# A change to a kernel

A Trainium2 kernel in raw Bass. Each change is traced through the code before it is run; then its result is given, and at the end why.

## The inputs

The reference program's inputs, by name, type and shape:

~~~text
x: float32 [6250, 128]
src: int32 [200000]
dst: int32 [200000]
edge_type_32: int32 [200000]
edge_weight: float32 [200000]
edge_weight1: float32 [200000, 1]
L0_gnn_W1: float32 [128, 256]
L0_gnn_b1: float32 [128]
L0_gnn_W2: float32 [128, 256]
L0_gnn_b2: float32 [128]
L1_gnn_weight: float32 [8, 128, 128]
L1_gnn_w_comp: float32 [32, 8]
L1_gnn_bias_param: float32 [128]
~~~

## The kernel

This version passes the check below. Parts that the changes do not touch are left out, as marked.

~~~python
import numpy as np
import concourse.bass as bass
from concourse import mybir
from contextlib import ExitStack
P = 128
N, E, D = 6250, 200000, 128
RELS, BASES = 32, 8
NBLK = -(-N // P)
NPAD = NBLK * P
NFULL = N // P
NREST = N - NFULL * P
HI = NPAD // P
TBLK = 13
TILES = 1568
# ... lines 15 to 23 left out
BATCH = 16
RING1 = 32
BY_ACT = 8
BY_POOL = 5
ON_DVE = BATCH - BY_POOL
ROW_GROUPS = [range(0, 5), range(5, 11), range(11, 18), range(18, 25)]
BY_SIGN = ROW_GROUPS[2][0]
SPAN = 8
STEP_TILES = 13
UNIT_TILES = 7
PARTS_OF_STEP = [(0, UNIT_TILES), (UNIT_TILES, STEP_TILES)]
HELD_UNITS = 5
HELD = HELD_UNITS * UNIT_TILES
BASIS = BASES * SPAN
REGION = 346
CLASSES = 7
CLASS_BLOCKS = NBLK // CLASSES
CLASS_TILES = 52
PER = 4
ROUNDS_SORTED = CLASS_TILES // PER
GROUPS = CLASSES * ROUNDS_SORTED
SLOTS = CLASSES * CLASS_TILES * P
PAD_RUN = SLOTS // P // 2
WIDE = 42
WIDE_BASIS = BASES * WIDE
STEPS = (TILES - REGION) // STEP_TILES
# ... lines 50 to 59 left out
CHUNKS = []
for first, sizes, bank0 in PASSES:
# ... lines 62 to 71 left out
OUT_CHUNKS = [(at, min(OUT_BLOCKS, NBLK - at)) for at in range(0, NBLK, OUT_BLOCKS)]
BLOCK_TILES = E // N
LATEST = 20
EARLIEST = LATEST + 2 * STEP_TILES - 2
NODES_SORTED = REGION * P * N // E
# ... lines 77 to 83 stand in the diff
    return max(AHEAD_S * r - EARLY_S, 0) // P
def group_of(i):
    return i % CLASSES * ROUNDS_SORTED + i // CLASSES
def ended_in(b):
    if b == NBLK - 1:
        return STEPS - 1
    return -(-(BLOCK_TILES * (b + 1) + LATEST - REGION) // STEP_TILES) - 1
EVENTS = [(ended_in(b), "gathered", b) for b in range(FIRST_G, NBLK)]
# ... lines 92 to 98 left out
def consumed(n):
    step, ring, b = EVENTS[n]
    return "kept" if in_both(b) and ring == "gathered" else "joined" if in_both(b) else "rectified"
def reused(n):
    step, ring, b = EVENTS[n]
    return b + RING_BLOCKS <= (NBLK - 1 if ring == "gathered" else LAST_S)
def wraps(n):
    step, ring, b = EVENTS[n]
# ... lines 107 to 109 left out
def events_to(step, what):
    return len([n for n, event in enumerate(EVENTS) if event[0] <= step and what(n)])
CHUNK_DONE = [max(EVENTS[n][0] for n in range(len(EVENTS)) if EVENTS[n][2] // OUT_BLOCKS == c) + 1 for c in range(len(OUT_CHUNKS))]
OUT_ORDER = sorted(range(len(OUT_CHUNKS)), key=lambda c: (CHUNK_DONE[c], c))
OUT_AT = []
for c in OUT_ORDER:
    OUT_AT.append(max(CHUNK_DONE[c], OUT_AT[-1] + 3 if OUT_AT and CHUNK_DONE[c] < STEPS - 2 else CHUNK_DONE[c]))
BLOCK_ORDER = [n for n in range(len(EVENTS)) if consumed(n) != "kept"]
def rectified_through(c):
    return len([n for n in BLOCK_ORDER if n <= max(m for m in BLOCK_ORDER if EVENTS[m][2] // OUT_BLOCKS == c)])
UNITS = []
for step in range(STEPS):
    if step == 0:
        UNITS.append((0, "turn", 0))
    UNITS.append((step, "tile", 0))
    if step < GROUPS:
        UNITS += [(step, "wide", i) for i in range(PER)]
# ... lines 127 to 132 stand in the diff
    return 2 * k + min(k, TYPED)
def scatter_after(t):
    return FIRST_SCATTER + t * 8 // 11
def rows_until(half):
    return sum(PARTS_OF_STEP[n % 2][1] - PARTS_OF_STEP[n % 2][0] for n in range(half % HELD_UNITS, half + 1, HELD_UNITS))
def groups_to(step):
    return min(step + 1, GROUPS)
def marked_to(step):
    return 2 * (step + 1) + groups_to(step)
# ... lines 142 to 156 left out
RING = 16
# ... lines 158 to 161 left out
def regular(nc, flag, x, src, dst, etype, w, w1, lin1, b1, lin2, b2, Wrel, wcomp, brel, out):
    with ExitStack() as ctx:
        def sb(name, shape, dt=F32):
            return ctx.enter_context(nc.sbuf_tensor(name, shape, dt))
        def sem(name):
            return nc.alloc_semaphore(name=name)
# ... lines 168 to 176 left out
        XT = sb("XT", [P, NPAD])
# ... lines 178 to 182 left out
        ident = sb("ident", [P, P])
        ident_h = sb("ident_h", [P, P], F16)
        ones = sb("ones", [P, P])
# ... lines 186 to 194 left out
        rel_of = sb("rel_of", [P, 2])
# ... lines 196 to 244 left out
        RELT = [cut(19328, 512), h1_flat[:, 5632:6144]]
        ETB = [cut(20864 + j * 512, 512).bitcast(I32) for j in range(2)]
        G = cut(0, HELD * D).rearrange("p (t c) -> p t c", c=D)
# ... lines 248 to 250 left out
        C2 = [cut(10880 + j * PER * WIDE_BASIS, PER * WIDE_BASIS).rearrange("p (t b j) -> p t b j", b=BASES, j=WIDE) for j in range(2)]
        HALF_ST2 = CLASS_BLOCKS * PER * P // 2
        ST2 = [h1_flat[:, j * HALF_ST2:(j + 1) * HALF_ST2].bitcast(BF16).rearrange("p (k e) -> p k e", e=PER * P) for j in range(2)]
        GT = [unused[:, j * 512:(j + 1) * 512] for j in range(2)]
        G2 = [cut(17280 + j * PER * D, PER * D).rearrange("p (t c) -> p t c", c=D) for j in range(2)]
        HR2 = [h1_flat[:, 3584 + j * 512:4096 + j * 512] for j in range(2)]
        HY2 = [h1_flat[:, 4608 + j * 512:5120 + j * 512] for j in range(2)]
        HR_SORTED, HR_MIXED = cut(20352, 512), cut(19840, 512)
        PLACE = XT[:, 5368:5368 + STEP_TILES * SPAN].rearrange("p (t j) -> p t j", j=SPAN)
        ETB2 = [XT[:, 5504 + j * 64:5568 + j * 64].bitcast(F16) for j in range(2)]
        RELT2 = [XT[:, 5632 + j * P:5760 + j * P] for j in range(2)]
# ... lines 262 to 287 left out
        def bank(b, n=512, off=0):
            return PS[:, b * 512 + off:b * 512 + off + n]
# ... lines 290 to 350 left out
        s_y = sem("residual_added")
# ... lines 352 to 360 left out
        s_low = sem("x1_low_parts_made")
        s_zero = sem("rings_zeroed")
# ... lines 363 to 368 stand in the diff
        s_c = sem("matrix_made")
        s_gath = [sem(f"nodes_gathered{j}") for j in range(HELD_UNITS)]
        s_u = sem("basis_sums_made")
        s_turned = sem("sources_turned_copied")
        s_bp = sem("blocks_multiplied")
        s_addg = sem("gathered_sums_added")
        s_adds = sem("sorted_sums_added")
        s_freed = sem("ring_blocks_zeroed")
        s_kept = sem("gathered_parts_kept")
# ... lines 378 to 384 stand in the diff
        s_r4 = sem("region_records_made")
        s_memb = sem("members_marked")
# ... lines 387 to 421 left out
        def messages_of(c):
            if OUT_CHUNKS[c][0] > LAST_S:
                return HR2[c % 2]
            return HR_MIXED if sum(OUT_CHUNKS[c]) > LAST_S + 1 else HR_SORTED
        def ring_block(ring, b):
            at = b % RING_BLOCKS * P
            return (SUMS_G if ring == "gathered" else SUMS_S)[:, :, at:at + P]
# ... lines 429 to 435 stand in the diff
        def _(sp):
            NATDi, NATD2i = NATD.bitcast(I32), NATD2.bitcast(I32)
# ... lines 438 to 464 left out
            for k in range(4):
                sp.dma_start(wcd[k * RELS:(k + 1) * RELS, k, :], wcomp).then_inc(s_small, 16)
# ... lines 467 to 493 left out
            def types_spread(s):
# ... lines 495 to 499 left out
                if s >= 2:
                    sp.wait_ge(s_rel, marked_to(s - 2))
                if s < GROUPS:
                    first = group_of(s) * PER * P
                    for c in range(PER):
                        sp.dma_start(ETB2[s % 2][c * RELS:(c + 1) * RELS, :], bass.AP(srel_d.tensor, first + c * P, [[0, RELS], [1, P]])).then_inc(s_etb2[s % 2], 16)
                for t in range(4):
# ... lines 507 to 509 left out
                    sp.dma_start(to[:, 0:n, :], bass.AP(etype.tensor, tile * P, [[0, RELS], [4 * P, n], [1, P]])).then_inc(s_etb[s % 2], 16)
                    if t + 4 * n < STEP_TILES and tile + 4 * n == WHOLE:
                        sp.dma_start(to[:, n, 0:HALF_TILE], bass.AP(etype.tensor, WHOLE * P, [[0, RELS], [1, HALF_TILE]])).then_inc(s_etb[s % 2], 16)
# ... lines 513 to 516 left out
            def stored(m):
                at, nb = OUT_CHUNKS[OUT_ORDER[m]]
                sp.wait_ge(s_ln, len(CHUNKS) + m + 1)
                if at + nb <= NFULL:
                    sp.dma_start(rows(out, at, nb), HY2[m % 2][:, 0:nb * P].rearrange("p (b c) -> p b c", c=D)).then_inc(s_out[m % 2], 16)
                else:
                    sp.dma_start(out[NFULL * P:N, :], HY2[m % 2][0:NREST, 0:D]).then_inc(s_out[m % 2], 16)
# ... lines 524 to 531 left out
            def residual_loaded(m):
# ... lines 533 to 539 left out
                sp.dma_start(in_blocks(HY2[m % 2], nb), rows(x1_d, at, nb)).then_inc(s_resid[m % 2], 16)
            kept = loaded = 0
# ... lines 542 to 559 left out
        def _(pool):
# ... lines 561 to 567 left out
            nc.gpsimd.memset(ident[:], 1.0).then_inc(s_ident, 1)
# ... lines 569 to 631 left out
            kept = 0
# ... lines 633 to 652 left out
            for t in range(REGION, TILES):
                step, j = divmod(t - REGION, STEP_TILES)
                n, i = 2 * step + j // UNIT_TILES, j % UNIT_TILES
                if i == 0 and n >= HELD_UNITS:
                    half = n - HELD_UNITS
# ... lines 658 to 661 left out
        def _(act):
            act.wait_ge(s_heads, TBLK)
            for b in range(4):
                n = min(512, TBLK * P - b * 512)
                nc.scalar.activation(HEADS[:, b * 512:b * 512 + n], bank(b, n), ACT.Copy).then_inc(s_headc, 1)
            act.wait_ge(s_natw, 48)
            nc.scalar.activation(REC_of[:, 2, :], NATW.rearrange("p k c -> p (k c)"), ACT.Copy).then_inc(s_recw, 1)
# ... lines 669 to 677 left out
            for area in (NATS, NATE[:, 0:TYPED, :]):
                nc.scalar.activation(area, area.bitcast(I32), ACT.Copy).then_inc(s_natf, 1)
            act.wait_ge(s_wt, 1)
            nc.scalar.activation(WT_sb[:].rearrange("p a b -> p (a b)"), bank(7), ACT.Copy).then_inc(s_wtc, 1)
            def copied(k):
                n = windows_in(k)
                act.wait_ge(s_kt, k + 1)
                for j, t in enumerate((K1T, K2T, WWT)):
                    nc.scalar.activation(t[:, k * P:k * P + n], bank(6 + k % 2, n, j * P), ACT.Copy).then_inc(s_ktc, 1)
            def tiles(k):
                n = min(P, TILES - k * P)
                act.wait_ge(s_nt, k + 1)
                for j, t in ((0, SRC), (2, ET), (3, NORM)):
# ... lines 691 to 693 left out
                    nc.scalar.activation(t[:, k * P:k * P + m], bank(5, m, j * P), ACT.Copy).then_inc(s_ntc, 1)
            def weighted(n, q):
                if q == 0:
                    act.wait_ge(s_hot, n + 1)
                for i in (range(0, 4), range(4, BY_ACT))[q]:
                    v, r = n * BATCH + i, n % 2 * BATCH + i
                    nc.scalar.activation(S1[:, r, :], S1[:, r, :], ACT.Copy, scale=WWT[:, v:v + 1]).then_inc(s_wa, 1)
# ... lines 701 to 703 left out
            for k in range(WBLK):
                if k + 1 < WBLK:
                    copied(k + 1)
                for i in range(windows_in(k) // GROUP):
# ... lines 708 to 714 left out
                    nc.scalar.activation(ST[0:M1, n % 3, q * GROUP * P:(q + 1) * GROUP * P],
                                         PS[0:M1, q * GROUP * P:(q + 1) * GROUP * P], ACT.Copy).then_inc(s_ev, 1)
                    if i == 4 and k < TBLK:
                        tiles(k)
            def x_copied(c):
                n = min(4, NBLK - 4 * c) * P
                act.wait_ge(s_xt, c + 1)
                nc.scalar.activation(XT[:, c * 512:c * 512 + n], bank(7, n), ACT.Copy).then_inc(s_xtc, 1)
            for a, t in enumerate((SRC, LOC, ET, NORM)):
# ... lines 724 to 728 left out
                nc.scalar.activation(R4[:, :, a], t[:, 0:REGION], ACT.Copy).then_inc(s_r4, 1)
# ... lines 730 to 732 left out
            for h in PARTS:
                n = min(P, REGION - h * P)
                nc.scalar.activation(TOTALS[0:n, :, h], bank(7, CLASSES, 256 + h * CLASSES)[0:n, :], ACT.Copy).then_inc(s_totc, 1)
            for c, (at, nb, b) in enumerate(CHUNKS):
                n = nb * P
                act.wait_ge(s_hT, c + 1)
                nc.scalar.activation(XT[:, cols(at, nb)], bank(7, n), ACT.Relu, bias=bcol[:, 0:1]).then_inc(s_h1T, 1)
# ... lines 740 to 742 left out
                nc.scalar.activation(H1[:, at:at + nb, :].rearrange("p a b -> p (a b)"), bank(b, n), ACT.Copy).then_inc(s_h1, 1)
            def sorted_copied():
                act.wait_ge(s_tab2, 1)
                n = GROUPS * PER
                for t, at in ((LOC2, bank(7, n)), (NORM2, bank(0, n))):
                    nc.scalar.activation(t, at.rearrange("p (c q) -> p q c", c=PER), ACT.Copy).then_inc(s_sortcp, 1)
            def hidden(c):
# ... lines 750 to 753 left out
                nc.scalar.activation(HR[h][:, 0:n], bank(turned_bank(c), n), ACT.Relu, bias=bcol[:, 2:3]).then_inc(s_relu, 1)
            def squares(c):
# ... lines 756 to 758 left out
                for j in range(nb):
                    nc.scalar.activation(SQ[:, j * P:(j + 1) * P], bank(b, P, j * P), ACT.Square, accum_out=st[:, h, 0, j:j + 1]).then_inc(s_sq, 1)
                act.wait_ge(s_sq, at + nb)
                nc.scalar.activation(st[:, h, 1, 0:nb], st[:, h, 0, 0:nb], ACT.Sqrt).then_inc(s_nrm, 1)
            def deviation(c):
                nb, h = CHUNKS[c][1], c % 2
                act.wait_ge(s_var, c + 1)
                nc.scalar.activation(st[:, h, 3, 0:nb], mv[:, h, 0:nb, 1], ACT.Sqrt, bias=eps_ln[:, 0:1]).then_inc(s_std, 1)
            def applied(c):
# ... lines 768 to 770 left out
                for j in range(nb):
                    made = made_in(c)[:, j * P:(j + 1) * P]
                    last = nc.scalar.activation(made, made, ACT.Identity, scale=st[:, h, 4, j:j + 1], bias=st[:, h, 5, j:j + 1])
                last.then_inc(s_ln, 1)
            def halved(c):
                at, nb, b = CHUNKS[c]
                act.wait_ge(s_ln, c + 1)
                nc.scalar.activation(XS[:, at:at + nb, 0, :], in_blocks(made_in(c), nb), ACT.Copy).then_inc(s_high, 1)
                act.wait_ge(s_left, c + 1)
                nc.scalar.activation(XS[:, at:at + nb, 1, :], in_blocks(left_in(c), nb), ACT.Copy).then_inc(s_mid, 1)
            for p in range(4):
# ... lines 782 to 796 left out
                    if c < KEPT_CHUNK:
                        halved(c)
# ... lines 799 to 804 stand in the diff
                    act.wait_ge(s_c, 2 * (s - 1))
                    act.wait_ge(s_c2, groups_to(s - 2))
                n = (STEP_TILES + (PER if s < GROUPS else 0)) * BASES
                nc.scalar.activation(COEF[s % 2][:, 0:n], bank(7, n), ACT.Copy).then_inc(s_coefc, 1)
            def sources_copied(i):
                act.wait_ge(s_gs, i + 1)
                if i >= 2:
                    act.wait_ge(s_u, UNIT[i - 2, "turn", 0] + 1)
                nc.scalar.activation(GT[i % 2], bank(2), ACT.Copy).then_inc(s_gc, 1)
            def turned_copied(i):
                n = UNIT[i, "turn", 0]
# ... lines 816 to 822 stand in the diff
                if consumed(n) == "kept":
                    nc.scalar.activation(kept_part(b), product_at(), ACT.Copy).then_inc(s_kept, 1)
                else:
# ... lines 826 to 832 stand in the diff
                        nc.scalar.activation(to, kept_part(b), ACT.Relu, bias=bcol[:, 1:2]).then_inc(s_act, 1)
                    else:
                        nc.scalar.activation(to, product_at(), ACT.Relu, bias=bcol[:, 1:2]).then_inc(s_act, 1)
                if reused(n):
                    width = P + (SPAN if ring == "gathered" else WIDE) * wraps(n)
                    at = b % RING_BLOCKS * P
                    sums = (SUMS_G if ring == "gathered" else SUMS_S)[:, :, at:at + width]
                    nc.scalar.activation(sums, zero[:, 0:1].unsqueeze(2).to_broadcast([P, BASES, width]), ACT.Copy).then_inc(s_freed, 1)
            def rooted(m):
                at, nb = OUT_CHUNKS[OUT_ORDER[m]]
                h = m % 2
# ... lines 844 to 853 stand in the diff
                    halved(KEPT_CHUNK + s)
                for n in events_in(s - 1):
                    block_taken(n)
                for m in range(len(OUT_ORDER)):
                    if OUT_AT[m] == s - 1:
                        rooted(m)
                if s + 2 < GROUPS:
                    sources_copied(s + 2)
                if s + 2 < STEPS:
# ... lines 863 to 868 stand in the diff
            pe.wait_ge(s_ident, 2)
            for k in range(TBLK):
                pe.wait_ge(s_diag, k + 1)
                nc.tensor.matmul(bank(k // 4, P, k % 4 * P), ones[:], DIAG[:, k, :], start=True, stop=True).then_inc(s_heads, 1)
            pe.wait_ge(s_iota, 1)
            nc.tensor.matmul(bank(4, P), ident[:], iota[:], start=True, stop=True).then_inc(s_num, 1)
            pe.wait_ge(s_small, N_SMALL)
            for j in range(4):
                last = nc.tensor.transpose(bank(7, P, j * P), wtmp[:, j, :], ident[:])
# ... lines 878 to 932 left out
            def weight_sums(c):
# ... lines 934 to 941 left out
                nc.tensor.matmul(bank(7, nb * P), ones[:], ACC[p % 2][:, off:off + nb * P], start=True, stop=True).then_inc(s_rs, 1)
# ... lines 943 to 986 left out
            def sorted_transposed():
                pe.wait_ge(s_locn, 1)
                pe.wait_ge(s_sorted, 16)
                pe.wait_ge(s_y, PASS_CHUNKS[3][0])
# ... lines 991 to 995 left out
                nc.tensor.matmul(bank(7, 1, 500), ones[:], bad[:, 12:13], start=True, stop=True).then_inc(s_sortt, 1)
            for l in range(2):
                for p, (at, sizes, bank0) in enumerate(PASSES):
                    before = (l, p - 1) if p else (l - 1, 3)
                    for k in range(NBLK):
                        n = (l * 4 + p) * NBLK + k
                        pe.wait_ge(s_ld[n % 4], 16 * (n // 4 + 1))
                        if k == 0 and l * 4 + p >= 2:
# ... lines 1004 to 1006 left out
                            else:
                                pe.wait_ge(s_y, done - len(CHUNKS))
# ... lines 1009 to 1026 left out
                        if before[0] >= 0:
# ... lines 1028 to 1030 left out
                            if k % 4 == 0 and 1 <= k // 4 <= len(todo):
                                linear(before[0], todo[k // 4 - 1])
                            if k % 4 == 3 and 1 <= k // 4 <= len(todo):
                                turned(before[0], todo[k // 4 - 1])
# ... lines 1035 to 1038 left out
                    linear(1, c + 1)
                turned(1, c)
            def coefficients(s):
# ... lines 1042 to 1047 stand in the diff
                for q in range(-(-STEP_TILES // 4)):
                    k = min(4, STEP_TILES - 4 * q)
                    last = nc.tensor.matmul(bank(7, k * BASES, q * 4 * BASES), RELT[s % 2][0:k * RELS, q * P:(q + 1) * P],
                                            wcd[0:k * RELS, 0:k, :].rearrange("p a b -> p (a b)"), start=True, stop=True)
                last.then_inc(s_coef, 1)
            def sources(i, part):
# ... lines 1054 to 1057 left out
                first = group_of(i) // ROUNDS_SORTED * CLASS_BLOCKS
                begin, end = SOURCE_PARTS[part]
                pe.wait_ge(s_low, CHUNK_OF[first + end - 1] + 1)
                for j in range(begin, end):
                    for a, rows_part in enumerate((XS[:, first + j, 0, :], XS[:, first + j, 1, :], LOW[:, first + j, :])):
                        last = nc.tensor.matmul(bank(2), rows_part, ST2[i % 2][:, j, :],
                                                start=(j == 0 and a == 0), stop=(j == CLASS_BLOCKS - 1 and a == 2))
# ... lines 1065 to 1078 stand in the diff
                half = 2 * s + i
                pe.wait_ge(s_c, half + 1)
# ... lines 1081 to 1087 stand in the diff
                n = UNIT[i, "turn", 0]
# ... lines 1089 to 1113 stand in the diff
            def result_transposed(m):
# ... lines 1115 to 1124 stand in the diff
            coefficients(1)
            for i in range(2):
                for part in range(len(SOURCE_PARTS)):
# ... lines 1128 to 1131 left out
            for s in range(OUT_AT[-1] + 1):
                if s < STEPS:
# ... lines 1134 to 1158 left out
        def _(dve):
            n_chain = [0]
            def link(ins):
                n_chain[0] += 1
                ins.then_inc(s_dve, 1)
                dve.wait_ge(s_dve, n_chain[0])
            nc.vector.memset(ones[:], 1.0).then_inc(s_const, 1)
# ... lines 1166 to 1171 left out
            for k in range(TBLK):
                nc.vector.tensor_scalar(DIAG[:, k, :], ident[:], hc[:, k:k + 1], None, ALU.mult).then_inc(s_diag, 1)
# ... lines 1174 to 1242 left out
            def batch(n):
                if n >= 2:
                    dve.wait_ge(s_bmm, (n - 1) * BATCH // GROUP)
                first = n % 2 * BATCH
                part, whole, rest = slice(first, first + ON_DVE), slice(first, first + BATCH), slice(first + BY_ACT, first + ON_DVE)
                nc.vector.tensor_tensor(S1[:, part, :], bank(4, M1).unsqueeze(1).to_broadcast([P, ON_DVE, M1]),
                                        each(K1T, n)[:, 0:ON_DVE, :].to_broadcast([P, ON_DVE, M1]), ALU.is_equal).then_inc(s_hot, 1)
                nc.vector.tensor_tensor(S2[:, whole, :], bank(4, P).unsqueeze(1).to_broadcast([P, BATCH, P]),
                                        each(K2T, n).to_broadcast([P, BATCH, P]), ALU.is_equal).then_inc(s_s2, 1)
# ... lines 1252 to 1314 left out
                nc.vector.tensor_tensor(SLOT, POS, SPILT, ALU.add).then_inc(s_pos, 1)
            def wide_places():
# ... lines 1317 to 1322 stand in the diff
                link(nc.vector.scalar_tensor_tensor(begun[:, 0:1], base_of[:, CLASSES - 1:CLASSES], -float(ROUNDS_SORTED), NODE[:, 0:1], ALU.mult, ALU.add))
                link(nc.vector.tensor_scalar(begun[:, 0:1], begun[:, 0:1], float(AHEAD_S), -float(EARLY_S), ALU.mult, ALU.add))
# ... lines 1325 to 1327 left out
                link(nc.vector.tensor_scalar(begun[:, 3:4], begun[:, 2:3], float(RING_NODES - WIDE), None, ALU.add))
# ... lines 1329 to 1353 left out
            def stats(h, nb, count, to, by_act=False):
# ... lines 1355 to 1364 left out
                for j in range(nb):
                    made = to[:, j * P:(j + 1) * P]
                    link(nc.vector.tensor_scalar(made, made, mv[:, h, j, 0:1], st[:, h, 4, j:j + 1], ALU.subtract, ALU.mult))
                dve.sem_inc(s_ln, 1)
            def finished(c):
# ... lines 1370 to 1378 left out
                dve.sem_inc(s_y, 1)
# ... lines 1380 to 1420 left out
                return t.unsqueeze(2).to_broadcast([P, k, n])
            def numbers(k, n):
# ... lines 1423 to 1438 stand in the diff
                link(nc.vector.tensor_tensor(PLACE, numbers(STEP_TILES, SPAN), spread(of_step(LOC, s), STEP_TILES, SPAN), ALU.is_equal))
                nc.vector.tensor_tensor(PLACE, PLACE, spread(of_step(NORM, s), STEP_TILES, SPAN), ALU.mult).then_inc(s_place, 1)
                dve.wait_ge(s_place, s + 1)
                dve.wait_ge(s_coefc, s + 1)
                coef = COEF[s % 2][:, 0:STEP_TILES * BASES].rearrange("p (t b) -> p t b", b=BASES)
                if s >= 2:
                    dve.wait_ge(s_u, UNIT[s - 2, "tile", 1] + 1)
                for first, end in PARTS_OF_STEP:
                    ks, n = slice(first, end), end - first
                    nc.vector.tensor_tensor(C[s % 2][:, ks, :, :], coef[:, ks, :].unsqueeze(3).to_broadcast([P, n, BASES, SPAN]),
                                            PLACE[:, ks, :].unsqueeze(2).to_broadcast([P, n, BASES, SPAN]), ALU.mult).then_inc(s_c, 1)
            def wide_matrix(i):
# ... lines 1451 to 1455 left out
                if i >= 2:
                    dve.wait_ge(s_u, UNIT[i - 2, "wide", PER - 1] + 1)
                dve.wait_ge(s_coefc, i + 1)
                coef = COEF[i % 2][:, STEP_TILES * BASES:(STEP_TILES + PER) * BASES].rearrange("p (t b) -> p t b", b=BASES)
                nc.vector.tensor_tensor(C2[i % 2], coef.unsqueeze(3).to_broadcast([P, PER, BASES, WIDE]),
                                        PLACE2.unsqueeze(2).to_broadcast([P, PER, BASES, WIDE]), ALU.mult).then_inc(s_c2, 1)
# ... lines 1462 to 1472 left out
            def tile_heads(s, i):
                first, end = PARTS_OF_STEP[i]
                return heads_loaded(table[0:1, REGION + s * STEP_TILES + first:REGION + s * STEP_TILES + end])
            def tile_added(s, i, j, base):
                n = UNIT[s, "tile", i]
                if j == 0:
                    dve.wait_ge(s_u, n + 1)
                count = added_tiles(s, i) - PARTS_OF_STEP[i][1] + PARTS_OF_STEP[i][0] + j
# ... lines 1481 to 1487 stand in the diff
                count = added_wide(i, c) - 1
# ... lines 1489 to 1495 stand in the diff
                step, ring, b = EVENTS[n]
                before = [m for m in events_in(step) if m < n and EVENTS[m][1] == ring and wraps(m)]
                if ring == "gathered":
                    dve.wait_ge(s_addg, added_after(step - 1, ring) + STEP_TILES + len(before))
                    nc.vector.tensor_tensor(SUMS_G[:, :, 0:SPAN], SUMS_G[:, :, 0:SPAN], SUMS_G[:, :, RING_NODES:RING_G], ALU.add).then_inc(s_addg, 1)
                else:
                    dve.wait_ge(s_adds, added_after(step - 1, ring) + PER + len(before))
                    nc.vector.tensor_tensor(SUMS_S[:, :, 0:WIDE], SUMS_S[:, :, 0:WIDE], SUMS_S[:, :, RING_NODES:RING_S], ALU.add).then_inc(s_adds, 1)
            def joined(n):
                step, ring, b = EVENTS[n]
                dve.wait_ge(s_bp, n + 1)
                dve.wait_ge(s_kept, b - FIRST_G + 1)
                nc.vector.tensor_tensor(kept_part(b), kept_part(b), product_at(), ALU.add).then_inc(s_join, 1)
# ... lines 1509 to 1517 stand in the diff
                for j in range(nb):
                    link(nc.vector.bn_aggr(mv[:, h, j, :], bn[:, h, j, :]))
                dve.sem_inc(s_var, 1)
            def normalized(m):
                at, nb = OUT_CHUNKS[OUT_ORDER[m]]
# ... lines 1523 to 1525 left out
                for j in range(nb):
                    made = HY2[h][:, j * P:(j + 1) * P]
                    link(nc.vector.tensor_scalar(made, made, mv[:, h, j, 0:1], st[:, h, 4, j:j + 1], ALU.subtract, ALU.mult))
# ... lines 1529 to 1544 stand in the diff
                if s < STEPS:
                    for j, base in enumerate(first):
# ... lines 1547 to 1554 stand in the diff
                if s < GROUPS:
                    wide_added(s, 0, wide[0])
                    wide_added(s, 1, wide[1])
                if s + 1 < GROUPS:
                    wide_matrix(s + 1)
                for n in events_in(s - 1):
                    if consumed(n) == "joined":
                        joined(n)
                for m in range(len(OUT_ORDER)):
                    if OUT_AT[m] == s - 2:
                        normalized(m)
                if s < STEPS:
# ... lines 1567 to 1569 left out
                    if s < GROUPS:
                        wide_added(s, 2, wide[2])
                        wide_added(s, 3, wide[3])
                    for j, base in enumerate(rest):
                        tile_added(s, 1, j, base)
                for n in events_in(s):
                    if wraps(n):
                        wrapped(n)
# ... lines 1578 to 1586 stand in the diff
    return not (isinstance(count, int) and count == 0)
def rounds(eng, n, step):
# ... lines 1589 to 1605 left out
        self.wide = self.bins + 1
# ... lines 1607 to 1619 left out
def general(nc, flag, x, src, dst, etype, w, w1, lin1, b1, lin2, b2, Wrel, wcomp, brel, out):
    with ExitStack() as ctx:
        def sb(name, shape, dt=F32):
            return ctx.enter_context(nc.sbuf_tensor("general_" + name, shape, dt))
        def sem(name):
            return ctx.enter_context(nc.semaphore("general_" + name))
# ... lines 1626 to 1639 left out
        G = sb("G", [P, RING, D + 1])
        sel = sb("sel", [P, RING, P])
        ident = sb("ident", [P, P])
# ... lines 1643 to 1645 left out
        ones = sb("ones", [P, P], F16)
# ... lines 1647 to 1672 left out
        bias = sb("bias", [1, 2, D])
# ... lines 1674 to 1702 left out
        def bank(b, n=512, off=0):
            return PS[:, b * 512 + off:b * 512 + off + n]
# ... lines 1705 to 1796 left out
                sp.dma_start(S[0][:, 0:RING, :], by_tile[:, 0:RING, :]).then_inc(srt[0]["first"], 16)
# ... lines 1798 to 1875 left out
        def _(act):
            with irregular(act):
# ... lines 1878 to 1969 left out
                def relations(i):
                    act.wait_ge(d["relT"], i + 1)
                    nc.scalar.activation(relT.rearrange("p a b -> p (a b)"), bank(0), ACT.Copy).then_inc(d["relTc"], 1)
# ... lines 1973 to 2007 left out
        def _(pe):
            with irregular(pe):
# ... lines 2010 to 2125 left out
                def relations(i):
                    pe.wait_ge(d["rel"], i + 1)
                    for q in range(4):
                        last = nc.tensor.matmul(bank(0, P, q * P), rel[:, q * QUART:(q + 1) * QUART, :].rearrange("p a b -> p (a b)"), ident_h[:], start=True, stop=True)
                    last.then_inc(d["relT"], 1)
# ... lines 2131 to 2173 left out
        def _(dve):
            with irregular(dve):
                n_chain = [0]
                def link(ins):
                    n_chain[0] += 1
                    ins.then_inc(s_dve, 1)
                    dve.wait_ge(s_dve, n_chain[0])
# ... lines 2181 to 2216 left out
                def starts(s):
                    st, d, L = SORTS[s], srt[s], SORTS[s].lanes
                    tiles, incl, ones_r, first = (tot[:, j, 0:st.bins] for j in range(4))
# ... lines 2220 to 2396 left out
                                nc.vector.tensor_tensor(a, a, sums(t), ALU.add).then_inc(d["add"][q], 1)
# ... lines 2398 to 2448 left out
                def relations(i):
                    dve.wait_ge(d["rec"][0], i + (1 + R0[2]))
                    nc.vector.tensor_tensor(rel, numbers(RELS), spread(rringf[:, :, 3], RELS), ALU.is_equal).then_inc(d["rel"], 1)
# ... lines 2452 to 2478 left out
                        nc.vector.tensor_tensor(a, a, bank(6 + t // HALF, DWIN, t % HALF * DWIN), ALU.add).then_inc(d["add"][q], 1)
# ... lines 2480 to 2490 left out
                def joined(i):
# ... lines 2492 to 2529 left out
~~~

## The check

Each version is built for the chip and then run in the instruction-level simulator with its race detector on. The run must end, and the outputs must be finite and agree with the reference within bounds. A version can fail by a data race, a semaphore race, a deadlock, NaN or inf, wrong values, a read of memory that it has not written, or a refusal by the build. The simulator fills memory that was never written with NaN and refuses most reads of bytes that still belong to an earlier tile.

## Change 1, to the kernel above

~~~diff
--- before.py
+++ after.py
@@ -77,7 +77,8 @@
 FIRST_G = (NODES_SORTED - 64) // P
 LAST_S = (NODES_SORTED + 64) // P
 AHEAD_S, EARLY_S = 112, 116
-UNIT_BANKS = [0, 1, 5, 6]
+UNIT_BANKS = [0, 1, 3, 4, 5, 6]
+RING_BANKS = len(UNIT_BANKS)
 KEPT_CHUNK = 10
 SOURCE_PARTS = [(0, 3), (3, 5), (5, CLASS_BLOCKS)]
 def sorted_begun(r):
@@ -127,6 +128,8 @@
     UNITS.append((step, "tile", 1))
     if step + 1 < GROUPS:
         UNITS.append((step + 1, "turn", 0))
+    UNITS += [(step, "result", m) for m in range(len(OUT_AT)) if OUT_AT[m] == step]
+UNITS += [(step, "result", m) for step in range(STEPS, OUT_AT[-1] + 1) for m in range(len(OUT_AT)) if OUT_AT[m] == step]
 UNIT = {u: n for n, u in enumerate(UNITS)}
 TYPED = -(-REGION // P)
 def copies_to(k):
@@ -363,6 +366,7 @@
         s_rel = sem("relations_marked")
         s_etb = [sem(f"types_spread{j}") for j in range(2)]
         s_etb2 = [sem(f"sorted_types_spread{j}") for j in range(2)]
+        s_apart = sem("relations_apart")
         s_coef = sem("coefficients_multiplied")
         s_coefc = sem("coefficients_copied")
         s_place = sem("places_scaled")
@@ -378,7 +382,6 @@
         s_join = sem("parts_joined")
         s_act = sem("messages_rectified")
         s_resid = [sem(f"residual_loaded{j}") for j in range(2)]
-        s_ft = sem("messages_transposed")
         s_out = [sem(f"out_stored{j}") for j in range(2)]
         s_sortc = sem("sort_constants_made")
         s_pad = sem("slots_padded")
@@ -429,7 +432,7 @@
         def kept_part(b):
             return KEPT[:, (b - FIRST_G) * P:(b - FIRST_G + 1) * P]
         def product_at():
-            return bank(4, P)
+            return bank(7, P, 256)
         def in_blocks(t, nb):
             return t[:, 0:nb * P].rearrange("p (k c) -> p k c", c=D)
         @block.sync
@@ -799,6 +802,21 @@
                 if p == 2:
                     sorted_copied()
             nch = len(CHUNKS)
+            def relations(s):
+                if s >= 2:
+                    act.wait_ge(s_coef, s - 1)
+                full, last = STEP_TILES // 4 * P, STEP_TILES % 4 * RELS
+                act.wait_ge(s_etb[s % 2], 64 * (s // 2 + 1) + (16 if s == STEPS - 1 else 0))
+                nc.scalar.activation(RELT[s % 2][:, 0:full], ETB[s % 2][:, 0:full], ACT.Square, bias=rel_of[:, 0:1]).then_inc(s_apart, 1)
+                nc.scalar.activation(RELT[s % 2][0:last, full:full + P], ETB[s % 2][0:last, full:full + P], ACT.Square, bias=rel_of[0:last, 0:1]).then_inc(s_apart, 1)
+                if s < GROUPS:
+                    act.wait_ge(s_etb2[s % 2], 16 * PER * (s // 2 + 1))
+                    nc.scalar.activation(RELT2[s % 2], ETB2[s % 2], ACT.Square, bias=rel_of[:, 0:1]).then_inc(s_apart, 1)
+                act.wait_ge(s_apart, marked_to(s))
+                nc.scalar.activation(RELT[s % 2][:, 0:full], RELT[s % 2][:, 0:full], ACT.Relu, scale=-1.0, bias=ones[:, 0:1]).then_inc(s_rel, 1)
+                nc.scalar.activation(RELT[s % 2][0:last, full:full + P], RELT[s % 2][0:last, full:full + P], ACT.Relu, scale=-1.0, bias=ones[0:last, 0:1]).then_inc(s_rel, 1)
+                if s < GROUPS:
+                    nc.scalar.activation(RELT2[s % 2], RELT2[s % 2], ACT.Relu, scale=-1.0, bias=ones[:, 0:1]).then_inc(s_rel, 1)
             def coefficients_copied(s):
                 act.wait_ge(s_coef, s + 1)
                 if s >= 2:
@@ -816,7 +834,7 @@
                 act.wait_ge(s_u, n + 1)
                 if i >= 2:
                     act.wait_ge(s_u, UNIT[i - 2, "wide", PER - 1] + 1)
-                nc.scalar.activation(G2[i % 2].rearrange("p t c -> p (t c)"), bank(UNIT_BANKS[n % 4]), ACT.Copy).then_inc(s_turned, 1)
+                nc.scalar.activation(G2[i % 2].rearrange("p t c -> p (t c)"), bank(UNIT_BANKS[n % RING_BANKS]), ACT.Copy).then_inc(s_turned, 1)
             def block_taken(n):
                 step, ring, b = EVENTS[n]
                 act.wait_ge(s_bp, n + 1)
@@ -826,7 +844,8 @@
                     c = b // OUT_BLOCKS
                     earlier = [o for o in range(len(OUT_CHUNKS)) if o < c and messages_of(o) is messages_of(c)]
                     if earlier:
-                        act.wait_ge(s_ft, OUT_ORDER.index(earlier[-1]) + 1)
+                        m = OUT_ORDER.index(earlier[-1])
+                        act.wait_ge(s_u, UNIT[OUT_AT[m], "result", m] + 1)
                     to = messages_of(c)[:, b % OUT_BLOCKS * P:(b % OUT_BLOCKS + 1) * P]
                     if consumed(n) == "joined":
                         act.wait_ge(s_join, b - FIRST_G + 1)
@@ -844,10 +863,13 @@
                 act.wait_ge(s_var, nch + m + 1)
                 nc.scalar.activation(st[:, h, 3, 0:nb], mv[:, h, 0:nb, 1], ACT.Sqrt, bias=eps_ln[:, 0:1]).then_inc(s_std, 1)
             act.wait_ge(s_const, 4)
+            relations(0)
+            relations(1)
             coefficients_copied(0)
             coefficients_copied(1)
             sources_copied(0)
             turned_copied(0)
+            relations(2)
             sources_copied(1)
             for s in range(OUT_AT[-1] + 3):
                 if KEPT_CHUNK + s < len(CHUNKS):
@@ -863,6 +885,8 @@
                     coefficients_copied(s + 2)
                 if s + 1 < GROUPS:
                     turned_copied(s + 1)
+                if s + 3 < STEPS:
+                    relations(s + 3)
         @block.tensor
         def _(pe):
             pe.wait_ge(s_const, 4)
@@ -1042,6 +1066,9 @@
                 pe.wait_ge(s_rel, marked_to(s))
                 if s:
                     pe.wait_ge(s_coefc, s)
+                before = events_to(s - 3, lambda n: True)
+                if before:
+                    product_taken(before - 1)
                 if s < GROUPS:
                     nc.tensor.matmul(bank(7, PER * BASES, STEP_TILES * BASES), RELT2[s % 2],
                                      wcd[0:PER * RELS, 0:PER, :].rearrange("p a b -> p (a b)"), start=True, stop=True)
@@ -1065,14 +1092,16 @@
                 if end == CLASS_BLOCKS:
                     last.then_inc(s_gs, 1)
             def unit_bank_free(n):
-                if n >= 4:
-                    step, kind, i = UNITS[n - 4]
+                if n >= RING_BANKS:
+                    step, kind, i = UNITS[n - RING_BANKS]
                     if kind == "tile":
                         pe.wait_ge(s_addg, added_tiles(step, i))
                     elif kind == "wide":
                         pe.wait_ge(s_adds, added_wide(step, i))
+                    elif kind == "turn":
+                        pe.wait_ge(s_turned, step + 1)
                     else:
-                        pe.wait_ge(s_turned, step + 1)
+                        pe.wait_ge(s_y, len(CHUNKS) + i + 1)
             def tiles_summed(s, i):
                 n = UNIT[s, "tile", i]
                 unit_bank_free(n)
@@ -1081,7 +1110,7 @@
                 pe.wait_ge(s_gath[half % HELD_UNITS], 16 * rows_until(half))
                 first, end = PARTS_OF_STEP[i]
                 for j in range(end - first):
-                    last = nc.tensor.matmul(bank(UNIT_BANKS[n % 4], BASIS, j * BASIS), G[:, half % HELD_UNITS * UNIT_TILES + j, :],
+                    last = nc.tensor.matmul(bank(UNIT_BANKS[n % RING_BANKS], BASIS, j * BASIS), G[:, half % HELD_UNITS * UNIT_TILES + j, :],
                                             C[s % 2][:, first + j, :, :].rearrange("p b j -> p (b j)"), start=True, stop=True)
                 last.then_inc(s_u, 1)
             def sources_turned(i):
@@ -1089,25 +1118,28 @@
                 unit_bank_free(n)
                 pe.wait_ge(s_gc, i + 1)
                 for c in range(PER):
-                    last = nc.tensor.transpose(bank(UNIT_BANKS[n % 4], P, c * P), GT[i % 2][:, c * P:(c + 1) * P], ident[:])
+                    last = nc.tensor.transpose(bank(UNIT_BANKS[n % RING_BANKS], P, c * P), GT[i % 2][:, c * P:(c + 1) * P], ident[:])
                 last.then_inc(s_u, 1)
             def wide_summed(i, c):
                 n = UNIT[i, "wide", c]
                 unit_bank_free(n)
                 pe.wait_ge(s_turned, i + 1)
                 pe.wait_ge(s_c2, i + 1)
-                nc.tensor.matmul(bank(UNIT_BANKS[n % 4], WIDE_BASIS), G2[i % 2][:, c, :], C2[i % 2][:, c, :, :].rearrange("p b j -> p (b j)"),
+                nc.tensor.matmul(bank(UNIT_BANKS[n % RING_BANKS], WIDE_BASIS), G2[i % 2][:, c, :], C2[i % 2][:, c, :, :].rearrange("p b j -> p (b j)"),
                                  start=True, stop=True).then_inc(s_u, 1)
+            def product_taken(n):
+                if consumed(n) == "kept":
+                    pe.wait_ge(s_kept, len([m for m in range(n + 1) if consumed(m) == "kept"]))
+                elif consumed(n) == "joined":
+                    pe.wait_ge(s_join, len([m for m in range(n + 1) if consumed(m) == "joined"]))
+                else:
+                    pe.wait_ge(s_act, len([m for m in range(n + 1) if consumed(m) != "kept"]))
             def block_multiplied(n):
                 step, ring, b = EVENTS[n]
                 pe.wait_ge(s_addg if ring == "gathered" else s_adds, added_after(step, ring))
+                pe.wait_ge(s_coefc, min(step + 3, STEPS))
                 if n:
-                    if consumed(n - 1) == "kept":
-                        pe.wait_ge(s_kept, len([m for m in range(n) if consumed(m) == "kept"]))
-                    elif consumed(n - 1) == "joined":
-                        pe.wait_ge(s_join, len([m for m in range(n) if consumed(m) == "joined"]))
-                    else:
-                        pe.wait_ge(s_act, len([m for m in range(n) if consumed(m) != "kept"]))
+                    product_taken(n - 1)
                 for a in range(BASES):
                     last = nc.tensor.matmul(product_at(), Wr[:, a, :], ring_block(ring, b)[:, a, :], start=(a == 0), stop=(a == BASES - 1))
                 last.then_inc(s_bp, 1)
@@ -1115,10 +1147,11 @@
                 c = OUT_ORDER[m]
                 at, nb = OUT_CHUNKS[c]
                 pe.wait_ge(s_act, rectified_through(c))
-                pe.wait_ge(s_y, len(CHUNKS) + m)
+                n = UNIT[OUT_AT[m], "result", m]
+                unit_bank_free(n)
                 for j in range(nb):
-                    last = nc.tensor.transpose(bank(3, P, j * P), messages_of(c)[:, j * P:(j + 1) * P], ident[:])
-                last.then_inc(s_ft, 1)
+                    last = nc.tensor.transpose(bank(UNIT_BANKS[n % RING_BANKS], P, j * P), messages_of(c)[:, j * P:(j + 1) * P], ident[:])
+                last.then_inc(s_u, 1)
             pe.wait_ge(s_relu, len(CHUNKS))
             pe.wait_ge(s_y, len(CHUNKS))
             coefficients(0)
@@ -1317,6 +1350,7 @@
                 link(nc.vector.tensor_copy(rel_of[:, 0:1].bitcast(I32), NODE[:, 0:1]))
                 link(nc.vector.tensor_scalar(rel_of[:, 0:1].bitcast(I32), rel_of[:, 0:1].bitcast(I32), RELS - 1, None, ALU.bitwise_and))
                 link(nc.vector.tensor_copy(rel_of[:, 1:2], rel_of[:, 0:1].bitcast(I32)))
+                link(nc.vector.tensor_scalar(rel_of[:, 0:1], rel_of[:, 1:2], -1.0, None, ALU.mult))
                 link(nc.vector.tensor_scalar(base_of[:, 0:CLASSES - 1], iota[:, 1:CLASSES], float(ROUNDS_SORTED), None, ALU.mult))
                 link(nc.vector.tensor_scalar(base_of[:, CLASSES:2 * CLASSES - 1], base_of[:, 0:CLASSES - 1], NODE[:, 0:1], None, ALU.is_le, ALU.add,
                                              accum_out=base_of[:, CLASSES - 1:CLASSES]))
@@ -1423,16 +1457,6 @@
                 return iota[:, 0:n].unsqueeze(1).to_broadcast([P, k, n])
             def of_step(t, s):
                 return t[:, REGION + s * STEP_TILES:REGION + (s + 1) * STEP_TILES]
-            def relations(s):
-                if s >= 2:
-                    dve.wait_ge(s_coef, s - 1)
-                if s < GROUPS:
-                    dve.wait_ge(s_etb2[s % 2], 16 * PER * (s // 2 + 1))
-                    nc.vector.tensor_scalar(RELT2[s % 2], ETB2[s % 2], rel_of[:, 1:2], None, ALU.is_equal).then_inc(s_rel, 1)
-                dve.wait_ge(s_etb[s % 2], 64 * (s // 2 + 1) + (16 if s == STEPS - 1 else 0))
-                full, last = STEP_TILES // 4 * P, STEP_TILES % 4 * RELS
-                nc.vector.tensor_scalar(RELT[s % 2][:, 0:full], ETB[s % 2][:, 0:full], rel_of[:, 1:2], None, ALU.is_equal).then_inc(s_rel, 1)
-                nc.vector.tensor_scalar(RELT[s % 2][0:last, full:full + P], ETB[s % 2][0:last, full:full + P], rel_of[0:last, 1:2], None, ALU.is_equal).then_inc(s_rel, 1)
             def matrix(s):
                 if s:
                     dve.wait_ge(s_c, 2 * s)
@@ -1481,7 +1505,7 @@
                 if count:
                     dve.wait_ge(s_addg, count)
                 a = SUMS_G[:, :, bass.ds(base, SPAN)]
-                nc.vector.tensor_tensor(a, a, bank(UNIT_BANKS[n % 4], BASIS, j * BASIS).rearrange("p (b j) -> p b j", j=SPAN), ALU.add).then_inc(s_addg, 1)
+                nc.vector.tensor_tensor(a, a, bank(UNIT_BANKS[n % RING_BANKS], BASIS, j * BASIS).rearrange("p (b j) -> p b j", j=SPAN), ALU.add).then_inc(s_addg, 1)
             def wide_added(i, c, base):
                 n = UNIT[i, "wide", c]
                 dve.wait_ge(s_u, n + 1)
@@ -1489,7 +1513,7 @@
                 if count:
                     dve.wait_ge(s_adds, count)
                 a = SUMS_S[:, :, bass.ds(base, WIDE)]
-                nc.vector.tensor_tensor(a, a, bank(UNIT_BANKS[n % 4], WIDE_BASIS).rearrange("p (b j) -> p b j", j=WIDE), ALU.add).then_inc(s_adds, 1)
+                nc.vector.tensor_tensor(a, a, bank(UNIT_BANKS[n % RING_BANKS], WIDE_BASIS).rearrange("p (b j) -> p b j", j=WIDE), ALU.add).then_inc(s_adds, 1)
             def wide_heads(s):
                 return heads_loaded(TABLE2[:, PER * group_of(s):PER * (group_of(s) + 1)]) if s < GROUPS else []
             def wrapped(n):
@@ -1509,9 +1533,10 @@
             def summed(m):
                 at, nb = OUT_CHUNKS[OUT_ORDER[m]]
                 n, h = nb * P, m % 2
-                dve.wait_ge(s_ft, m + 1)
+                dve.wait_ge(s_u, UNIT[OUT_AT[m], "result", m] + 1)
                 dve.wait_ge(s_resid[h], 16 * (m // 2 + 1))
-                nc.vector.tensor_tensor(HY2[h][:, 0:n], bank(3, n), HY2[h][:, 0:n], ALU.add).then_inc(s_y, 1)
+                made = bank(UNIT_BANKS[UNIT[OUT_AT[m], "result", m] % RING_BANKS], n)
+                nc.vector.tensor_tensor(HY2[h][:, 0:n], made, HY2[h][:, 0:n], ALU.add).then_inc(s_y, 1)
                 dve.wait_ge(s_y, len(CHUNKS) + m + 1)
                 for j in range(nb):
                     link(nc.vector.bn_stats(bn[:, h, j, :], HY2[h][:, j * P:(j + 1) * P]))
@@ -1529,16 +1554,13 @@
                 dve.sem_inc(s_ln, 1)
             dve.wait_ge(s_ln, len(CHUNKS))
             dve.wait_ge(s_node, 2 * len(CHUNKS))
-            relations(0)
-            relations(1)
             sources(0)
             matrix(0)
             wide_matrix(0)
             sources(1)
-            relations(2)
             sources(2)
             dve.wait_ge(s_zero, 2)
-            first = tile_heads(0, 0)
+            first, wide, rest = tile_heads(0, 0), wide_heads(0), tile_heads(0, 1)
             for s in range(OUT_AT[-1] + 3):
                 if KEPT_CHUNK + s < len(CHUNKS):
                     split(KEPT_CHUNK + s)
@@ -1547,8 +1569,6 @@
                         tile_added(s, 0, j, base)
                 if s + 1 < STEPS:
                     matrix(s + 1)
-                if s < STEPS:
-                    wide, rest = wide_heads(s), tile_heads(s, 1)
                 for m in range(len(OUT_ORDER)):
                     if OUT_AT[m] == s - 1:
                         summed(m)
@@ -1578,9 +1598,7 @@
                 if s + 3 < GROUPS:
                     sources(s + 3)
                 if s + 1 < STEPS:
-                    first = tile_heads(s + 1, 0)
-                if s + 3 < STEPS:
-                    relations(s + 3)
+                    first, wide, rest = tile_heads(s + 1, 0), wide_heads(s + 1), tile_heads(s + 1, 1)
 def up(n, m):
     return -(-n // m) * m
 def due(count):
~~~

### Trace

1. The hunks in order.
- `UNIT_BANKS` goes from four banks to six, [0, 1, 3, 4, 5, 6]; `RING_BANKS` is 6.
- `UNITS` gains ("result", m) entries at the end of a step, and after the last step.
- `s_apart` is new and `s_ft` goes.
- `product_at` moves from bank 4 to bank 7, columns 256 to 383.
- ACT gets `relations(s)`: Square into RELT and RELT2, then Relu in place. Calls come before the loop and at the end of an iteration.
- `turned_copied` and `block_taken` index the ring modulo 6 and wait on `s_u`.
- PE: `coefficients` waits for products, `block_multiplied` waits on `s_coefc`, `unit_bank_free` knows results, and `result_transposed` becomes a unit.
- DVE: rel_of column 0 is negated, `relations` is removed, `summed` reads the ring, and the heads are loaded together.

2. Arithmetic of the new relations. Square gives (type - rel)^2, since rel_of[:, 0:1] is now `rel_of[:, 1:2]` times -1.0. Relu with scale -1.0 and bias 1 gives 1 for equality and 0 for a distance of at least 1. Types are small integers, so this is exact. ETB is read as int32; ACT already reads int32 in `area.bitcast(I32)`. Could stale bits overflow? An int32 near 2.1e9 squares to about 4.6e18, finite, and Relu gives 0. An fp16 type up to 65504 squares to 4.3e9. ETB2 is filled by four DMAs of 32 rows by 128, which covers all 128 rows and columns. With full = 384 and last = 32, the operands match the old shapes.

3. In-place pair. The Trainium skill states that a semaphore is often needed for a dependency on the same engine. `act.wait_ge(s_apart, marked_to(s))` supplies it. At s = 0 three Squares give 3 and marked_to(0) = 2 + 1 = 3. At s = 1 the total is 6. At s = 91, GROUPS = 7 * 13 = 91 is passed: 2 * 92 + 91 = 275, and two Squares are added to the 273 of s = 90. The last, s = 93, has 279. `s_rel` has the same totals, so the waits of SP and PE still match.

4. Reuse of RELT and ETB. Square of s = 2 writes RELT[0], which `coefficients(0)` reads; `act.wait_ge(s_coef, 1)` orders it. SP refills ETB[0] for s = 2 after `s_rel` reaches marked_to(0), which follows the Squares that read it. Loads are awaited at 64, 64, 128, and at s = 93 at 64 * 47 + 16. These buffers are ordered.

5. Does ACT see rel_of and free memory at `relations(0)`? DVE writes rel_of through `link`, so the negation has finished before DVE goes on. ACT waited on `s_tab2` in `sorted_copied`, behind PE's wait on `s_locn`; whether `s_locn` follows `wide_places` is in omitted lines. The old DVE calls stood behind `s_ln >= len(CHUNKS)` and `s_node >= 2 * len(CHUNKS)`. ACT's printed waits show only s_ln through chunk 9 by `halved`, plus `s_etb` and `s_etb2`. ETB2 lies in XT at 5504 and RELT2 at 5632, and ETB and RELT[0] share the cut region. SP's loads must therefore follow release of neighbouring bytes, but the first waits in `types_spread` are left out. RELT[1], h1_flat 5632 to 6143, is the weakest spot. No printed late access conflicts with it; HY2 ends at 5631. This remains a risk, not a shown fault.

6. Ring order. From step 1 to step 89, UNITS per step are tile 0, four wides, tile 1, next turn, then any result. Let a result at such a step s be n. Then tile 0 of s + 1 is n + 1, the wides n + 2 to n + 5, and tile 1 is n + 6, which waits for `s_y` at len(CHUNKS) + m + 1. DVE does `summed(m)` in iteration s + 1 after tile part 0, which needs only n + 1. No cycle arises. The result itself waits for n - 6, the first wide of s, added in DVE iteration s. Wide 3 of s + 1 waits for turn n - 1, copied in ACT iteration s. The PE loop body is omitted, so its issue order is taken to match UNITS.

7. Banks 3 and 4 first serve units 2 and 3, the first wides. `pe.wait_ge(s_relu, len(CHUNKS))` and `pe.wait_ge(s_y, len(CHUNKS))` precede them. The iota in bank 4 served the early DVE batches, before these passes.

8. Bank 7 now holds coefficients in columns 0 to 135 and the product from 256. The Trainium skill warns that two engines on one bank and quadrant collide even at disjoint columns, so exclusion is needed in both directions. `block_multiplied` waits for `s_coefc >= min(step + 3, STEPS)`: copies 0 to step + 2 are done. `coefficients(s)` waits for the last event through s - 3, and earlier ones are chained by `product_taken(n - 1)`. So coefficients step + 3 follow the consumption of that step's products, whether by ACT or DVE. A joined product counts through `s_join`, incremented by the DVE read itself.

9. Could this lock up? For an event of step 41, ACT copies coefficients 43 in iteration 41; in iteration 42 it takes the event, then copies coefficients 44. PE must put the product between coefficients 43 and 44. ACT's printed order agrees; PE's line is omitted. The start=True of either group clears the bank's written bits, yet neither group is open when the other begins, as each helper issues its whole group at once. For small s, events_to(s - 3) is 0 and no wait is issued. `product_taken` is defined before `coefficients(0)` is called.

10. ACT progress. `relations(2)` waits for coefficients(0), which needs only `relations(0)`. In iteration s, `relations(s + 3)` needs `s_coef >= s + 2`, that is coefficients(s + 1), due before coefficients(s + 2), copied just above. SP's refill needs marked_to(s + 1), made two iterations earlier. The queue is not blocked on its own later work.

11. `s_ft` users. `block_taken` and `summed` now wait for `s_u` at the result's UNIT plus 1. The skill says matmuls complete in program order, so a total count identifies the result. The dropped `s_y >= len(CHUNKS) + m` protected bank 3 only; the ring wait replaces it, and HY2 keeps its residual waits.

12. Heads. Seven, four and six offsets are now live together, 17 registers. `heads_loaded` is omitted, so its limit cannot be judged. All are reloaded after the last `tile_added(s, 1)` of the step, so no value is overwritten before use in the Python order. From s = 91 `wide` is empty and unused.

13. Weighing. No certain fault is found. The riskiest new access is the product in bank 7 beside the coefficients, closed by `pe.wait_ge(s_coefc, min(step + 3, STEPS))` and `product_taken(before - 1)`. Next are the earlier ACT writes to RELT, a possible race, and the omitted PE order, a possible deadlock. The forecast is a pass.

Verdict before the run: it passes the check (chance of passing: 69 in 100).

### Result

The version passed the check. It also gave the right result on a Trainium2 chip.

## Why change 1 passed

A near version deadlocked:

~~~text
DeadlockException: Deadlock detected!
simulate(): machine quiescent with 5 timeline(s) still parked — deadlock:
  Core 0: PE waits for ACT, ACT waits for PE.
  The program has branches, so an instruction said to be still to come may never run.
  Core 0: PE is stuck at I-24029 (EventSemaphore, just before kernel.py:1128): sources_turned_copied (Sem200) is 27 and must be >= 28. ACT I-13279 (Activation, kernel.py:838) would add 1, but comes 1 instruction after I-13278, where ACT is stuck; 63 more instructions would add to it.
[cut]
~~~

From that version to this one:

~~~diff
--- before.py
+++ after.py
@@ -383,5 +383,4 @@
         s_act = sem("messages_rectified")
         s_resid = [sem(f"residual_loaded{j}") for j in range(2)]
-        s_ft = sem("messages_transposed")
         s_out = [sem(f"out_stored{j}") for j in range(2)]
         s_sortc = sem("sort_constants_made")
@@ -846,5 +845,6 @@
                     earlier = [o for o in range(len(OUT_CHUNKS)) if o < c and messages_of(o) is messages_of(c)]
                     if earlier:
-                        act.wait_ge(s_ft, OUT_ORDER.index(earlier[-1]) + 1)
+                        m = OUT_ORDER.index(earlier[-1])
+                        act.wait_ge(s_u, UNIT[OUT_AT[m], "result", m] + 1)
                     to = messages_of(c)[:, b % OUT_BLOCKS * P:(b % OUT_BLOCKS + 1) * P]
                     if consumed(n) == "joined":
@@ -1152,5 +1152,5 @@
                 for j in range(nb):
                     last = nc.tensor.transpose(bank(UNIT_BANKS[n % RING_BANKS], P, j * P), messages_of(c)[:, j * P:(j + 1) * P], ident[:])
-                last.then_inc(s_ft, 1)
+                last.then_inc(s_u, 1)
             pe.wait_ge(s_relu, len(CHUNKS))
             pe.wait_ge(s_y, len(CHUNKS))
@@ -1534,5 +1534,5 @@
                 at, nb = OUT_CHUNKS[OUT_ORDER[m]]
                 n, h = nb * P, m % 2
-                dve.wait_ge(s_ft, m + 1)
+                dve.wait_ge(s_u, UNIT[OUT_AT[m], "result", m] + 1)
                 dve.wait_ge(s_resid[h], 16 * (m // 2 + 1))
                 made = bank(UNIT_BANKS[UNIT[OUT_AT[m], "result", m] % RING_BANKS], n)
~~~

The easiest place to break is the unit count. `UNITS` now holds ("result", m) entries, and `UNIT` numbers them, so each unit after a result has a higher index, and its waits expect `s_u` to reach that index plus 1. What keeps this true is `last.then_inc(s_u, 1)` in `result_transposed`, one increment for each entry of `UNITS`. `block_taken` and `summed` wait on the same count. The rule comes from the code.

The near version differs there: `last.then_inc(s_ft, 1)`, with the two readers on `s_ft`. The result takes a unit number but adds nothing to `s_u`, so every later total stays short by one for each earlier result.

Its message has PE waiting for `sources_turned_copied` to be 28 while it is 27. The missing increment is ACT's next one, the Activation in `turned_copied`. ACT is stuck one instruction before it, on a wait for `s_u`: the cut message does not name the semaphore, but both waits that `turned_copied` places before that Activation are on `s_u`. PE makes no further `s_u` increments while parked, so the two wait for each other. How many results were missing by then is not shown.

The trace in hindsight. The forecast was right. Step 11 decided it in part: it sees that "a total count identifies the result", but never checks that each `UNITS` entry has one `s_u` increment, and step 13 names bank 7 as the riskiest access.

Step 1 is false where it says that `block_taken` indexes the ring modulo 6: only its wait on `s_u` is new, and it still reads `product_at()` or `kept_part(b)`. Step 5, "show only s_ln through chunk 9", is false: `halved` also waits on `s_left`, and `act.wait_ge(s_const, 4)` precedes `relations(0)`. Step 10, "needs only `relations(0)`", is false: PE first waits for `s_relu` and `s_y` at len(CHUNKS).

Steps 5, 6, 9 and 12 rested on left-out lines. The passing run settles, for the simulator, the doubts over early RELT writes, PE order and the 17 live heads.

To carry over. When a new kind of entry joins a list whose indices serve as semaphore totals, check that its last instruction increments that same semaphore once, and that its own readers wait on that total.
